# A change to a kernel

A Trainium2 kernel in raw Bass. Each change is traced through the code before it is run; then its result is given, and at the end why.

## The inputs

From the reference program:

~~~python
kernel_name = 'mk_audio_tower_d2_tok_audfeat1024_r4_10583d'
~~~

The reference program's inputs, by name, type and shape:

~~~text
x: float32 [64, 64, 256]
L0_tok_W1: float32 [1024, 256]
L0_tok_b1: float32 [256]
L0_tok_W2: float32 [256, 256]
L0_tok_b2: float32 [256]
L0_attn_w_q: float32 [256, 256]
L0_attn_w_k: float32 [256, 256]
L0_attn_w_v: float32 [256, 256]
L0_attn_w_o: float32 [256, 256]
L0_ffn_w_gate: float32 [256, 8]
L0_ffn_w_expert: float32 [256, 256]
L0_ffn_b_expert: float32 [256]
L1_attn_phazor_real: float32 [256]
L1_attn_phazor_imag: float32 [256]
L1_attn_phazor_init_real: float32 [256]
L1_attn_phazor_init_imag: float32 [256]
L1_attn_last_conv_real: float32 [256]
L1_attn_last_conv_imag: float32 [256]
L1_ffn_Wg: float32 [256, 8]
L1_ffn_W1: float32 [8, 256, 512]
L1_ffn_W2: float32 [8, 256, 512]
L1_ffn_W3: float32 [8, 512, 256]
~~~

## The kernel

This version passes the check below. Parts that the changes do not touch are left out, as marked.

~~~python
from contextlib import ExitStack
import concourse.bass as bass
from concourse import mybir
F32 = mybir.dt.float32
BF16 = mybir.dt.bfloat16
I32 = mybir.dt.int32
ALU = mybir.AluOpType
ACT = mybir.ActivationFunctionType
AX = mybir.AxisListType.X
def audio_tower_kernel(
    nc, x, W1, b1, W2, b2, w_q, w_k, w_v, w_o, w_gate, w_expert, b_expert,
    ph_re, ph_im, pi_re, pi_im, lc_re, lc_im, Wg, M1, M2, M3, out,
):
    P = 128
    B, V, T_IN = x.shape
    DM = W1.shape[1]
    CH = DM // P
    STRIDE = 8
    L = T_IN // STRIDE
    NTOK = B * L
    TILES = NTOK // P
    TS = 4
    STEPS = TILES // TS
    SB = B // STEPS
    SN = TS * P
    BT = P // L
# ... lines 27 to 30 left out
    E = w_gate.shape[1]
# ... lines 32 to 36 left out
    MAGIC = 12582912.0
# ... lines 38 to 47 left out
    HALVED = [FULL + n for n, kind in enumerate(ORDER) if kind == "T"]
# ... lines 49 to 54 left out
    assert L == 32 and BT == TS and HD == 16 and STEPS == 4 and SLOTS % 2 == 0 and FULL % 2 == 1
# ... lines 56 to 60 left out
    with ExitStack() as ctx:
        def sb(name, shape, dt=F32):
            return ctx.enter_context(nc.sbuf_tensor(name, shape, dt))
        def sem(name):
            return ctx.enter_context(nc.semaphore(name))
# ... lines 66 to 87 left out
        b1c = sb("b1c", [P, CH])
# ... lines 89 to 95 left out
        wm = sb("wm", [P, 4])
        wmi = sb("wmi", [P, 4])
        wsum = sb("wsum", [P, 4])
        H = sb("H", [P, TILES, DM])
# ... lines 100 to 111 left out
        KT = sb("KT", [P, TS, DBLK, 64])
# ... lines 113 to 119 left out
        VX_W = BT * TS * NH * VW
        W1s = part(M1s, VX_W, STRIDE * DM).rearrange("p (r d) -> p r d", r=STRIDE)
        h1T = part(M1s, VX_W + STRIDE * DM, CH * SN).rearrange("p (c n) -> p c n", c=CH)
        xin = part(M3s, 0, 2 * SB * T_IN).rearrange("p (u b t) -> p u b t", u=2, b=SB)
        xr = part(M2s, 0, 2 * STRIDE * SN).rearrange("p (u r b l) -> p u r b l", u=2, r=STRIDE, b=SB)
        xin_r = xin.rearrange("p u b (l r) -> p u r b l", r=STRIDE)
        RH = 3
        Vx = part(M1s, 0, BT * TS * NH * VW).rearrange("p (b t h n) -> p b t h n", b=BT, t=TS, h=NH)
        xT = part(x1, 0, CH * SN).rearrange("p (c n) -> p c n", c=CH)
        wraw = part(KT, 0, 4 * CH * DM).rearrange("p (w n) -> p w n", w=4)
# ... lines 130 to 133 left out
        biases = part(N3, 0, 2 * DM).rearrange("p (a d) -> p a d", a=2)
# ... lines 135 to 173 left out
        sv = sb("sv", [P, 20, CH])
        CT = sb("CT", [P, CH, L + 1])
        ST = sb("ST", [P, CH, L + 1])
        Wr = sb("Wr", [P, CH, L])
        Wi = sb("Wi", [P, CH, L])
        tmpT = sb("tmpT", [P, 4, CH, L])
# ... lines 180 to 200 left out
        bank = [psum[:, i, :] for i in range(8)]
        def banks(i):
            return psum[:, i:i + 2, :].rearrange("p a b -> p (a b)")
        d_w1, d_x0, d_x1, d_w2, d_b, d_att = (
            sem(n) for n in "d_w1 d_x0 d_x1 d_w2 d_b d_att".split())
        d_we, d_vec, d_moe, d_m3, d_vp = (
            sem(n) for n in "d_we d_vec d_moe d_m3 d_vp".split())
        d_xs = [sem(f"d_xs{i}") for i in range(STEPS)]
        d_copied, d_fetch0, d_fetch1, d_deliver, d_zero = (
            sem(n) for n in "d_copied d_fetch0 d_fetch1 d_deliver d_zero".split())
        d_acc = [sem(f"d_acc{i}") for i in range(STEPS)]
        v_gate_table, v_gate_slot, p_gate_table = (
            sem(n) for n in "v_gate_table v_gate_slot p_gate_table".split())
        g_const, g_pow, g_input_im, g_turned, v_state_re, v_state_im = (
            sem(n) for n in "g_const g_pow g_input_im g_turned v_state_re v_state_im".split())
        g_decay = sem("g_decay")
        v_tile, v_dst, v_ssm_added = (sem(n) for n in "v_tile v_dst v_ssm_added".split())
        v_chain, v_ask, v_batch_in, v_xq_rows, v_batch_att, v_oq_rows = (
            sem(n) for n in "v_chain v_ask v_batch_in v_xq_rows v_batch_att v_oq_rows".split())
        v_att_added, v_norm2, v_scales, v_qk, v_less_max, v_probsT = (
            sem(n) for n in "v_att_added v_norm2 v_scales v_qk v_less_max v_probsT".split())
        v_att_rows, v_abs_sum, v_ternary, v_ssm_out, v_mask = (
            sem(n) for n in "v_att_rows v_abs_sum v_ternary v_ssm_out v_mask".split())
        v_mask2, v_slot_expert, v_exp, v_gated, v_gate_in = (
            sem(n) for n in "v_mask2 v_slot_expert v_exp v_gated v_gate_in".split())
        v_logit_gap, v_norm3_in, v_norm4_in, v_columns_read, v_hot, v_row, v_src = (
            sem(n) for n in "v_logit_gap v_norm3_in v_norm4_in v_columns_read v_hot v_row v_src".split())
        v_kept, v_ffn_added, v_ranked, v_scan_in = (sem(n) for n in "v_kept v_ffn_added v_ranked v_scan_in".split())
        v_norm1_in, v_att_scale, a_norm1, a_att_quant, a_in_quant, a_norm2 = (
            sem(n) for n in "v_norm1_in v_att_scale a_norm1 a_att_quant a_in_quant a_norm2".split())
        p_abs_sum, p_ternaryT, p_layer1, p_layer2, p_batch_in, p_xqT = (
            sem(n) for n in "p_abs_sum p_ternaryT p_layer1 p_layer2 p_batch_in p_xqT".split())
        p_qkv, p_scores, p_values, p_batch_att, p_oqT, p_proj = (
            sem(n) for n in "p_qkv p_scores p_values p_batch_att p_oqT p_proj".split())
        p_norm2T, p_expert, p_places, p_places2, p_norm3T, p_ssm_rows = (
            sem(n) for n in "p_norm2T p_expert p_places p_places2 p_norm3T p_ssm_rows".split())
        p_norm4T, p_logits, p_slotT, p_up_h, p_up_g, p_actT = (
            sem(n) for n in "p_norm4T p_logits p_slotT p_up_h p_up_g p_actT".split())
        p_down, p_table = (
            sem(n) for n in "p_down p_table".split())
        a_norm3, a_norm4, a_ternaryT, a_pad, a_hidden, a_xqT = (
            sem(n) for n in "a_norm3 a_norm4 a_ternaryT a_pad a_hidden a_xqT".split())
        a_qkv, a_exp, a_oqT, a_norm2T, a_norm3T, a_norm4T = (
            sem(n) for n in "a_qkv a_exp a_oqT a_norm2T a_norm3T a_norm4T".split())
        a_pair_gate, a_gate, a_decay, a_slotT, a_silu, a_actT = (
# ... lines 246 to 253 stand in the diff
                eng.wait_ge(s, n)
        def done(slot, lag):
            return max(0, min(STEPS, slot - lag + 1))
        def together_of(i):
            return i - (D_LAG - B_LAG) + 1
        NORM2_ACT = 2
        def delivered(j):
            return 16 * (j + 1 + sum(h <= j for h in HALVED))
        def step_of(slot, lag):
            i = slot - lag
            return i if 0 <= i < STEPS else None
        LAGS = range(6)
        A_LAG, B_LAG, C_LAG, D_LAG, N_LAG, S_LAG = LAGS
        SLOTS_OF_STEPS = STEPS + C_LAG
        @block.sync
        def _(sp):
            w1_v = W1.rearrange("(v s r) d -> s v r d", s=2, r=STRIDE)
            xv = x.rearrange("b v t -> v b t")
            def load_x(i):
                s_x = (d_x0, d_x1)[i % 2]
# ... lines 274 to 282 stand in the diff
            sp.dma_start(W2s[:], W2.rearrange("(c p) d -> p c d", p=P)).then_inc(d_w2, 16)
            load_x(1)
            sp.dma_start(WE[:, :, 0:DM], w_expert.rearrange("(c p) d -> p c d", p=P)).then_inc(d_we, 16)
            sp.dma_start(WE[:, :, DM:], w_gate.rearrange("(c p) d -> p c d", p=P)).then_inc(d_we, 16)
            sp.dma_start(Wgs[:], Wg.rearrange("(c p) d -> p c d", p=P)).then_inc(d_we, 16)
            for i in range(2, STEPS):
                sp.wait_ge(a_plane, RH)
                wait(sp, a_sorted, i - 2)
                sp.wait_ge(v_plane, (STRIDE - RH) * (i - 1))
                load_x(i)
            sp.wait_ge(g_const, 20)
            sp.dma_start(acc[NTOK:NTOK + P, :], zeros).then_inc(d_zero, 16)
            for i in range(STEPS):
                sp.wait_ge(a_qkv, TS * (i + 1))
                if i > 0:
                    sp.wait_ge(p_values, BT * i)
                for b in range(BT):
                    for t in range(TS):
                        sp.dma_start(Vx[32 * t:32 * t + 32, b, t].rearrange("k h n -> k (h n)"),
                                     vtok[32 * b:32 * b + 32, t].rearrange("k h n -> k (h n)")).then_inc(d_vp, 16)
                if i == 1:
                    sp.wait_ge(a_sorted, STEPS - 1)
                    sp.wait_ge(v_plane, (STRIDE - RH) * STEPS)
                    sp.dma_start(M3s[:], M3.rearrange("e (c p) d -> p e c d", p=P)).then_inc(d_m3, 16)
                if i == 2:
                    sp.wait_ge(p_layer1, CH * STEPS)
                    sp.dma_start(M2s[:], M2.rearrange("e (c p) h -> p e c h", p=P)).then_inc(d_moe, 16)
            sp.wait_ge(p_values, BT * STEPS)
            sp.wait_ge(p_layer2, TS * STEPS)
            sp.dma_start(M1s[:], M1.rearrange("e (c p) h -> p e c h", p=P)).then_inc(d_moe, 16)
            for i in range(STEPS):
                sp.wait_ge(a_norm4, TS * (i + 1))
                sp.dma_start(xs_tiles[:, TS * i:TS * (i + 1), :], X4[i]).then_inc(d_xs[i], 16)
                sp.wait_ge(v_ssm_added, i + 1)
                sp.dma_start(acc_tiles[:, TS * i:TS * (i + 1), :], H[:, TS * i:TS * (i + 1), :]).then_inc(d_acc[i], 16)
            sp.wait_ge(d_deliver, delivered(MIXED - 1))
            sp.dma_start(out_rows.rearrange("(p r) d -> p (r d)", p=P),
                         acc[0:NTOK, :].rearrange("(p r) d -> p (r d)", p=P)).then_inc(d_copied, 16)
            sp.wait_ge(d_copied, 16)
            sp.wait_ge(d_deliver, delivered(SLOTS - 1))
        @block.gpsimd
        def _(pool):
# ... lines 325 to 327 left out
            for t, v in ((ident_b, 0.0), (ident, 0.0), (tri_b, 1.0), (batch_mean, 1.0 / L), (ones_e, 1.0),
# ... lines 329 to 340 left out
            bm = batch_mean[:].rearrange("p (a b) -> p a b", b=L)
            gp.affine_select(out=bm, in_=bm, compare_op=ALU.is_ge, fill=0.0, base=0,
                             pattern=[[-L, BT], [0, L]], channel_multiplier=1).then_inc(g_const, 1)
            pool.wait_ge(g_const, 17)
            gp.affine_select(out=bm, in_=bm, compare_op=ALU.is_ge, fill=0.0, base=L - 1,
                             pattern=[[L, BT], [0, L]], channel_multiplier=-1).then_inc(g_const, 1)
# ... lines 347 to 361 left out
            power(sv[:, 3, :], sv[:, 2, :])
            def cbl(u):
                return u.rearrange("p (c b l) -> p c b l", c=CH, l=L)
            def table(a):
                return a.rearrange("p c (a l) -> p c a l", a=1).to_broadcast([P, CH, SB, L])
# ... lines 367 to 370 left out
            def turn_re(i):
                uRs = uR[i % 2]
                pool.wait_ge(v_state_re, i + 1)
                gp.tensor_tensor(cbl(uRs), cbl(uRs), table(CT[:, :, 0:L]), ALU.mult).then_inc(g_turned, 1)
            def turn_im(i):
                pool.wait_ge(v_state_im, i + 1)
                gp.tensor_tensor(cbl(uI), cbl(uI), table(ST[:, :, 0:L]), ALU.mult).then_inc(g_turned, 1)
            for slot in range(SLOTS_OF_STEPS):
                iA, iB, iC, iD, iN, iS = (step_of(slot, lag) for lag in LAGS)
                if iA == 0:
                    pool.wait_ge(a_decay, 1)
                    gp.memset(RT, 0.0).then_inc(g_decay, 1)
                    pool.wait_ge(g_decay, 1)
                    rt = RT.rearrange("p (c b l) -> p c b l", c=CH, l=L)
                    for c in range(CH):
                        gp.tensor_scalar(rt[:, c, :, 1:L], rt[:, c, :, 1:L], sv[:, 4, c:c + 1], None, ALU.add
# ... lines 387 to 436 left out
            def deliver(j):
# ... lines 438 to 444 left out
                elif j < FULL:
                    to = acc[0:FIRST * P, :]
                elif j < MIXED:
# ... lines 448 to 472 left out
            for j in range(SLOTS):
                split = j - 1 in HALVED
                if split:
# ... lines 476 to 484 left out
                if j == 9:
                    rstd_norm4(3)
                if split:
                    deliver_high(j - 1)
                elif 0 < j <= MIXED:
                    deliver(j - 1)
                elif j > MIXED + 1:
                    deliver(j - 2)
            deliver(SLOTS - 2)
            deliver(SLOTS - 1)
        @block.scalar
# ... lines 496 to 524 stand in the diff
                    a.activation(Eb[:, b % 2], Eb[:, b % 2], ACT.Exp).then_inc(a_exp, 1)
            def gate_exp(i):
                act.wait_ge(v_gate_in, i + 1)
                a.activation(r0[:, 3], r0[:, 2], ACT.Exp).then_inc(a_gate, 1)
            def norm(S, i, rows, ready, signal):
                act.wait_ge(ready, i + 1)
                for t in range(TS):
                    a.activation(rows[:, t, :], H[:, TS * i + t, :], ACT.Identity, bias=S["am"][:, t:t + 1],
                                 scale=S["rstd"][:, t:t + 1]).then_inc(signal, 1)
            def att_columns(i):
                act.wait_ge(p_oqT, i + 1)
                wait(act, p_proj, TS * i)
                a.activation(oqT[:].rearrange("p c n -> p (c n)"), bank[3].bitcast(BF16), ACT.Copy).then_inc(a_oqT, 1)
            def att_quant(i):
                act.wait_ge(v_att_scale, i + 1)
                for t in range(TS):
                    r = a.activation(O[i % 2][:, t, :], O[i % 2][:, t, :], ACT.Copy, bias=MAGIC,
                                     scale=SD["s"][:, t:t + 1])
                r.then_inc(a_att_quant, 1)
            def norm2_rows(i):
                act.wait_ge(v_norm2, i + 1)
                for t in range(TS):
                    a.activation(O[i % 2][:, t, :], H[:, TS * i + t, :], ACT.Identity, bias=SD["am"][:, t:t + 1],
                                 scale=SD["rstd"][:, t:t + 1]).then_inc(a_norm2, 1)
            def norm2_columns(i):
                act.wait_ge(p_norm2T, i + 1)
                a.activation(xT.rearrange("p c n -> p (c n)"), banks(0), ACT.Copy).then_inc(a_norm2T, 1)
            def expert_rows(i, tiles=range(TS)):
                wait(act, v_ffn_added, i)
                for t in tiles:
                    act.wait_ge(p_expert, TS * i + t + 1)
                    a.activation(EO[:, t, :], bank[6 + t % 2][:, 0:DE], ACT.Copy).then_inc(a_expert, 1)
            def keys_masked(i):
                act.wait_ge(v_qk, i + 1)
                kT = ktok[:, 1, :].rearrange("p (t n k) -> p t n k", t=TS, n=DBLK)
                for h in range(2):
                    r = a.activation(KT[:, :, :, 32 * h:32 * (h + 1)], kT, ACT.Copy, scale=head_mask[:, h:h + 1])
                r.then_inc(a_k_masked, 1)
# ... lines 563 to 580 stand in the diff
                    gate_exp(iN)
                if together:
                    act.wait_ge(v_norm1_in, together_of(iB))
                    wait(act, p_expert, TS * done(slot - 1, D_LAG))
                    wait(act, v_xq_rows, iB)
                    for t in range(TS):
                        r = a.activation(x1[:, t, :], H[:, TS * iB + t, :], ACT.Identity, bias=nm1[:, t:t + 1],
                                         scale=SB1["rstd"][:, t:t + 1])
                    r.then_inc(a_norm1, 1)
                    att_quant(iD)
                elif iD is not None:
                    att_quant(iD)
                if iN is not None and (iN <= 1):
                    gate_exp(iN)
                if iC is not None and (together or iA is None):
                    exps(iC, range(0, 2))
                if together:
                    act.wait_ge(v_scales, iB + 1)
# ... lines 599 to 612 stand in the diff
                                     ).then_inc(a_ternaryT, 1)
                if iD is not None:
                    att_columns(iD)
                if iB is not None:
                    act.wait_ge(p_xqT, iB + 1)
                    wait(act, p_qkv, TS * iB)
                    a.activation(xqT[:].rearrange("p c n -> p (c n)"), bank[4].bitcast(BF16), ACT.Copy).then_inc(a_xqT, 1)
                if iA is not None and iA > 0:
                    hidden(1)
                if iC is not None and iN is None:
                    exps(iC, range(2, BT))
                if iA is not None and iC is not None:
                    embed(iA)
                if iB is not None:
# ... lines 627 to 631 left out
                    for t in range(TS):
                        act.wait_ge(p_qkv, TS * iB + t + 1)
                        qk = bank[(3, 5)[t % 2]]
                        a.activation(qtok[:, t, :], qk[:, 0:DM], ACT.Copy, scale=SB1["sw"][:, 0, t:t + 1])
                        a.activation(ktok[:, 0, DM * t:DM * (t + 1)], qk[:, DM:2 * DM], ACT.Copy,
                                     scale=SB1["sw"][:, 1, t:t + 1])
                        a.activation(vtok[:, t, :, 0:HD],
                                     bank[(2, 4)[t % 2]][:, 0:DM].rearrange("p (h d) -> p h d", d=HD),
                                     ACT.Copy, scale=SB1["sw"][:, 2, t:t + 1]).then_inc(a_qkv, 1)
                if iA is not None and iA > 0 and iC is None:
                    embed(iA)
                if iC is not None and iN is not None:
                    exps(iC, range(2, BT))
                if iN is not None:
# ... lines 646 to 650 left out
                    a.activation(xT3, banks(0), ACT.Copy).then_inc(a_norm3T, 1)
# ... lines 652 to 664 left out
            def norm4_columns(i):
                act.wait_ge(p_norm4T, i + 1)
                wait(act, p_logits, i)
                a.activation(x4T[i].rearrange("p c n -> p (c n)"), banks(0), ACT.Copy).then_inc(a_norm4T, 1)
            def table_rows(n):
                act.wait_ge(v_hot, n + 1)
                a.activation(tables[n][:, :, :, 1, :], in_slot[n], ACT.Copy, scale=row_p[:, 0:1]).then_inc(a_part, 1)
            def gap_exp(n, ts):
                act.wait_ge(v_logit_gap, n)
                a.activation(rs[:, 4, ts], rs[:, 3, ts], ACT.Exp).then_inc(a_pair_gate, 1)
# ... lines 675 to 692 left out
            a.activation(xT3, banks(4), ACT.Copy).then_inc(a_norm3T, 1)
# ... lines 694 to 698 left out
            def last_norm3_columns():
                act.wait_ge(p_norm3T, STEPS)
                act.wait_ge(v_columns_read, 1)
                for c in range(CH):
                    r = a.activation(xT3[:, SN * c:SN * (c + 1)], bank[(1, 7)[c]], ACT.Copy)
# ... lines 704 to 707 left out
            def late_norm4_columns(i):
                act.wait_ge(p_norm4T, i + 1)
                act.wait_ge(p_logits, i)
                for c in range(CH):
                    r = a.activation(x4T[i][:, c, :], bank[(1, 7)[c]], ACT.Copy)
                r.then_inc(a_norm4T, 1)
            def slot_rows(j, u):
                act.wait_ge(p_slotT, j + 1)
                a.activation(xrT[:, u].rearrange("p c n -> p (c n)"), bank[0][:, 0:DM], ACT.Copy).then_inc(a_slotT, 1)
# ... lines 717 to 719 left out
            def slot_act(j, u):
                act.wait_ge(p_actT, j + 1)
                a.activation(actT[:, u].rearrange("p c n -> p (c n)"), bank[4 + u], ACT.Copy).then_inc(a_actT, 1)
            def slot_out(j):
# ... lines 724 to 731 left out
                a.activation(yrow[:, j % 4, :], bank[6][:, 0:DM], ACT.Copy, scale=gate_slot[:, COLUMN[j]:COLUMN[j] + 1]
# ... lines 733 to 769 left out
        def _(dve):
            v = nc.vector
            chain = [0]
            def ln(ins):
                chain[0] += 1
                ins.then_inc(v_chain, 1)
                return chain[0]
            def own(n=None):
                dve.wait_ge(v_chain, chain[0] if n is None else n)
            asked = [0]
            def ask(ins):
                asked[0] += 1
# ... lines 782 to 800 stand in the diff
            ln(v.tensor_tensor(bias_rest, biases, hi, ALU.subtract))
            own()
            ln(v.tensor_copy(mid, bias_rest))
            ln(v.tensor_scalar(bias3[:], hi, ident[:, 0:1], None, ALU.mult))
            own()
            ln(v.tensor_tensor(bias_rest, bias_rest, mid, ALU.subtract))
# ... lines 807 to 812 stand in the diff
            ln(v.tensor_tensor(t[5], pr, pr, ALU.mult))
            ln(v.tensor_tensor(t[6], pim, pim, ALU.mult))
            ln(v.tensor_scalar(t[7], pr, -1.0, None, ALU.mult))
            ln(v.tensor_scalar(t[8], pim, -1.0, None, ALU.mult))
            own()
# ... lines 818 to 824 stand in the diff
            own()
            ln(v.tensor_tensor(t[9], t[9], t[10], ALU.add))
            own()
            ln(v.reciprocal(t[11], t[9]))
            own()
            ln(v.tensor_tensor(t[12], pr, t[11], ALU.mult))
            ln(v.tensor_tensor(t[13], pim, t[11], ALU.mult))
            own()
            ln(v.tensor_tensor(t[12], t[12], t[10], ALU.add))
            own()
            ln(v.tensor_tensor(t[14], t[12], t[12], ALU.mult))
# ... lines 836 to 853 stand in the diff
                ln(v.memset(CT[:, :, 0:1], 1.0))
                ln(v.memset(ST[:, :, 0:1], 0.0))
                ln(v.tensor_tensor(CT[:, :, 1:2], one(t[12]), one(t[3]), ALU.mult))
                ln(v.tensor_tensor(ST[:, :, 1:2], one(t[13]), one(t[3]), ALU.mult))
                own()
                n = 1
                while n < L:
                    cn = CT[:, :, n:n + 1].to_broadcast([P, CH, n])
                    sn = ST[:, :, n:n + 1].to_broadcast([P, CH, n])
                    q = [tmpT[:, k, :, 0:n] for k in range(4)]
                    ln(v.tensor_tensor(q[0], CT[:, :, 1:n + 1], cn, ALU.mult))
# ... lines 865 to 873 left out
                bc = lambda k: one(vec[:, k, :]).to_broadcast([P, CH, L])
                ln(v.tensor_tensor(q[0], CT[:, :, 0:L], bc(2), ALU.mult))
                ln(v.tensor_tensor(q[1], ST[:, :, 0:L], bc(3), ALU.mult))
                ln(v.tensor_tensor(q[2], CT[:, :, 0:L], bc(3), ALU.mult))
                ln(v.tensor_tensor(q[3], ST[:, :, 0:L], bc(2), ALU.mult))
# ... lines 879 to 891 left out
                dve.wait_ge(a_decay, 1)
                ln(v.tensor_tensor(t[18], t[14], t[4], ALU.mult))
                ln(v.scalar_tensor_tensor(t[19], t[16], -1.0, t[4], ALU.mult, ALU.mult))
            def norm_stats(S, rows, written=None):
                read = []
                for t_ in range(TS):
                    if written is not None and t_ < TS - 1:
                        own(written[t_])
                    elif written is not None:
# ... lines 901 to 911 left out
            def scales(S, rows, weights, signal, later=0):
                ln(v.tensor_reduce(S["am"][:], rows, AX, ALU.max, apply_absolute_value=True))
# ... lines 914 to 919 left out
                inverse = ln(v.reciprocal(S["s"][:], S["sa"][:]))
                for n_, (w_, extra) in enumerate(weights):
                    ln(v.tensor_scalar(S["sw"][:, n_, :], S["sa"][:], wm[:, w_:w_ + 1], extra, ALU.mult, ALU.mult))
# ... lines 923 to 926 left out
            def row_max(i, b):
                dve.wait_ge(p_scores, BT * i + b + 1)
                return ln(v.tensor_reduce(mx[:, b % 2, :], score_rows(b), AX, ALU.max))
            def less_max(i, b, found):
                own(found)
                wait(dve, v_probsT, BT * i + b - 1)
                m = mx[:, b % 2, :].rearrange("p (h a) -> p h a", a=1).to_broadcast([P, NH, 32])
# ... lines 934 to 945 left out
            te = lambda a_: a_.rearrange("p (t a) -> p t a", a=1).to_broadcast([P, a_.shape[-1], E])
            rw = lambda n_: rank_w[:].rearrange("p (a e) -> p a e", a=1).to_broadcast([P, n_, E])
            def best(logits, m, tie, oh, s1_, s2_):
                ln(v.tensor_reduce(m, logits, AX, ALU.max))
                own()
                chosen(logits, m, tie, oh, s1_, s2_)
            def chosen(logits, m, tie, oh, s1_, s2_):
# ... lines 953 to 957 left out
                ln(v.tensor_reduce(tie, s2_, AX, ALU.max))
# ... lines 959 to 961 left out
            cbl = lambda a_: a_.rearrange("p (c b l) -> p c b l", c=CH, l=L)
            tab = lambda a_: a_.rearrange("p c (a l) -> p c a l", a=1).to_broadcast([P, CH, SB, L])
            def top_expert(i):
# ... lines 965 to 967 left out
                own(ln(v.tensor_reduce(m, lg0, AX, ALU.max)))
# ... lines 969 to 972 left out
                own(ln(v.tensor_reduce(tie, r0[:, 1], AX, ALU.max)))
                v.tensor_tensor(mask_b[:, TS * i:TS * (i + 1), :], r0[:, 1], te(tie), ALU.is_equal).then_inc(v_mask, 1)
            def expert_gate(i, z):
# ... lines 976 to 980 left out
                ln(v.tensor_reduce(rg[:, 3, :], r0[:, 3], AX, ALU.add))
                dve.wait_ge(v_kept, i + 1)
                ln(v.tensor_reduce(rg[:, 2, :], r0[:, 4], AX, ALU.add))
                own()
                ln(v.reciprocal(rg[:, 4, :], rg[:, 3, :]))
# ... lines 986 to 988 left out
            def expert_part(i, tiles):
                return [ln(v.scalar_tensor_tensor(H[:, TS * i + t_, :], EO[:, t_, 0:DM], rg[:, 5, t_:t_ + 1],
                                                  H[:, TS * i + t_, :], ALU.mult, ALU.add)) for t_ in tiles]
            def expert_sum(i, added=()):
                added = list(added) + expert_part(i, range(len(added), TS - 1))
                t_ = TS - 1
                v.scalar_tensor_tensor(H[:, TS * i + t_, :], EO[:, t_, 0:DM], rg[:, 5, t_:t_ + 1], H[:, TS * i + t_, :],
                                       ALU.mult, ALU.add).then_inc(v_ffn_added, 1)
                norm_stats(SE, lambda t_: H[:, TS * i + t_, :], added + [(v_ffn_added, i + 1)])
# ... lines 998 to 1034 left out
            def state_angle(i):
                uRs = uR[i % 2]
                dve.wait_ge(v_state_re, i + 1)
                ln(v.tensor_tensor(cbl(uRs), cbl(uRs), tab(CT[:, :, 0:L]), ALU.mult))
                dve.wait_ge(v_state_im, i + 1)
                ln(v.tensor_tensor(cbl(uI), cbl(uI), tab(ST[:, :, 0:L]), ALU.mult))
# ... lines 1041 to 1044 left out
            def ssm_added(i, S, rows):
                dve.wait_ge(p_ssm_rows, i + 1)
                hh = H[:, TS * i:TS * (i + 1), :].rearrange("p t d -> p (t d)")
# ... lines 1048 to 1053 left out
                norm_stats(S, lambda t_: H[:, TS * i + t_, :])
# ... lines 1055 to 1084 left out
            def att_quant(i):
                dve.wait_ge(a_att_quant, i + 1)
                wait(dve, p_oqT, i)
                v.tensor_scalar(oq[:], O[i % 2][:], MAGIC, 127.0, ALU.subtract, ALU.min).then_inc(v_oq_rows, 1)
            def att_added(i):
                added = []
                for t_ in range(TS):
                    dve.wait_ge(p_proj, TS * i + 2 * (t_ // 2) + 2)
                    hrow = H[:, TS * i + t_, :]
# ... lines 1094 to 1098 left out
                norm_stats(SD, lambda t_: H[:, TS * i + t_, :], added + [(v_att_added, i + 1)])
                ask_rstd(SD)
            def att_norm2(i):
# ... lines 1102 to 1105 left out
                for t_ in range(TS):
                    r = v.tensor_scalar(O[i % 2][:, t_, :], H[:, TS * i + t_, :], SD["mv"][:, t_, 0:1],
                                        SD["rstd"][:, t_:t_ + 1], ALU.subtract, ALU.mult)
                r.then_inc(v_norm2, 1)
            def in_stats(i):
                dve.wait_ge(a_embed, i + 1)
                norm_stats(SB1, lambda t_: H[:, TS * i + t_, :])
# ... lines 1113 to 1121 left out
            def att_rows(i):
# ... lines 1123 to 1128 left out
                sums = [ln(v.reciprocal(recs[k], rows[k][:, :, :, HD:VW])) for k in range(4)]
                for k in range(4):
                    own(sums[k])
                    r = v.tensor_tensor(O[i % 2][:, :, HB * HD * k:HB * HD * (k + 1)].rearrange("p t (h d) -> p h t d", d=HD),
                                        rows[k][:, :, :, 0:HD], recs[k].to_broadcast([P, HB, TS, HD]), ALU.mult)
                r.then_inc(v_att_rows, 1)
                dve.wait_ge(v_att_rows, i + 1)
            for slot in range(SLOTS_OF_STEPS):
                iA, iB, iC, iD, iN, iS = (step_of(slot, lag) for lag in LAGS)
# ... lines 1138 to 1155 left out
                elif iB is not None:
# ... lines 1157 to 1164 left out
                if iB is not None:
                    if not together:
                        mean, r_ = SB1["mv"][:, :, 0], SB1["rstd"]
                        for t_ in range(TS):
                            ln(v.tensor_scalar(x1[:, t_, :], H[:, TS * iB + t_, :], mean[:, t_:t_ + 1],
# ... lines 1170 to 1177 left out
                    if not together:
                        dve.wait_ge(v_scales, iB + 1)
                        for t_ in range(TS):
                            ln(v.tensor_scalar(x1[:, t_, :], x1[:, t_, :], SB1["s"][:, t_:t_ + 1], MAGIC,
# ... lines 1182 to 1185 left out
                    dve.wait_ge(a_in_quant, together_of(iB))
                if iB is not None:
                    wait(dve, p_xqT, iB)
                    v.tensor_scalar(xq[:], x1[:], MAGIC, 127.0, ALU.subtract, ALU.min).then_inc(v_xq_rows, 1)
                if iN is not None:
                    expert_added(iN, bank[6])
                if iS is not None:
                    if iS == 0:
                        dve.wait_ge(a_k_masked, STEPS)
                        dve.wait_ge(g_decay, 1 + CH)
                    state_re(iS)
                if iC is not None:
# ... lines 1198 to 1204 stand in the diff
                if iN is not None:
                    answered()
                    minus_mean(SE, v_norm3_in)
                if iD is not None:
                    att_added(iD)
                if iS is not None:
                    state_im(iS)
                if iC is not None:
                    turn(iC, 2)
                    turn(iC, 3)
                if iD is not None:
                    att_norm2(iD)
                values_first = iA is not None and iC is not None
# ... lines 1218 to 1229 left out
            eb = lambda a_, n_: a_.rearrange("p (a e) -> p a e", a=1).to_broadcast([P, n_, E])
            kt = lambda a_, n_: a_.rearrange("p k (t a) -> p k t a", a=1).to_broadcast([P, 2, a_.shape[2], n_])
# ... lines 1232 to 1239 left out
            def top_one(lo, n, z):
# ... lines 1241 to 1244 left out
                ln(v.tensor_reduce(rs[:, 0, ts], fresh, AX, ALU.max))
# ... lines 1246 to 1257 left out
            def whole(out, counts, half, rows=P):
                own(ln(v.tensor_scalar(out, counts, half, rows * MAGIC, ALU.add, ALU.add)))
                own(ln(v.tensor_scalar(out, out, rows * MAGIC, 1.0 / rows, ALU.subtract, ALU.mult)))
            def first_slots(counts, n, ts):
# ... lines 1262 to 1278 left out
                pairs = ln(v.tensor_tensor(ra[:, 5:7, 0:n], ra[:, 0:2, 0:n], ra[:, 4:5, 0:n].to_broadcast([P, 2, n, E]),
# ... lines 1280 to 1282 left out
                own(pairs)
                where = ln(v.tensor_reduce(rs[:, 5:7, 0:n], ra[:, 5:7, 0:n], AX, ALU.add))
# ... lines 1285 to 1287 left out
                near = ln(v.tensor_scalar(slot_in[:, :, 0:n], rs[:, 5:7, 0:n], -(P - 1) / 2, P * MAGIC, ALU.add, ALU.add))
# ... lines 1289 to 1291 left out
                slots = ln(v.tensor_scalar(slot_in[:, :, 0:n], slot_in[:, :, 0:n], P * MAGIC, 1.0 / P,
# ... lines 1293 to 1384 left out
            def pair_slots(n, halves=False):
                ln(v.tensor_tensor(ra[:, 5:7, 0:n], ra[:, 0:2, 0:n], ra[:, 4:5, 0:n].to_broadcast([P, 2, n, E]), ALU.mult))
                own()
                ln(v.tensor_reduce(rs[:, 5:7, 0:n], ra[:, 5:7, 0:n], AX, ALU.add))
# ... lines 1389 to 1392 left out
            def spread_halves(n):
# ... lines 1394 to 1397 left out
                own(ln(v.tensor_scalar(half, low, HP * MAGIC, None, ALU.add)))
                own(ln(v.scalar_tensor_tensor(half, half, -HP * MAGIC, first, ALU.add, ALU.add)))
                own(ln(v.tensor_tensor(at, at, half, ALU.add)))
            def slots_hot(which, tiles, n, s):
                v.tensor_tensor(in_slot[which], kt(s[:, :, 0:tiles], n),
                                slot_no[:, 0:n].rearrange("p (k t s) -> p k t s", k=1, t=1).to_broadcast([P, 2, tiles, n]),
# ... lines 1404 to 1413 left out
            def rows_hot(i):
                v.tensor_tensor(in_row[i], kt(row_of[:, :, TS * i:TS * (i + 1)], P),
                                row_no[:].rearrange("p (k t s) -> p k t s", k=1, t=1).to_broadcast([P, 2, TS, P]),
                                ALU.is_equal).then_inc(v_row, 1)
            def experts_of(which, lo, n, ends):
                ln(v.tensor_tensor(cmp[which][:, 0:n], eb(ends, n),
                                   slot_no[:, 0:n].rearrange("p (s a) -> p s a", a=1).to_broadcast([P, n, E]), ALU.is_le))
                own()
                ln(v.tensor_reduce(exf[:, lo:lo + n], cmp[which][:, 0:n], AX, ALU.add))
# ... lines 1423 to 1432 left out
            def token_of(z, lo, n):
                f = [src_f[:, k, lo:lo + n] for k in range(3)]
                ln(v.tensor_reduce(f[1], z[:, 0:2 * n].rearrange("p (w s) -> p s w", w=2), AX, ALU.add))
# ... lines 1436 to 1447 left out
            def pair_first(ts):
                return ln(v.reciprocal(gates[:, 0, ts], rs[:, 7, ts]))
# ... lines 1450 to 1475 left out
            def slot_gates(which, lo, n, z):
                dve.wait_ge(p_gate_table, which + 1)
                v.tensor_reduce(gate_slot[:, lo:lo + n], z[:, 0:3 * n].rearrange("p (m s) -> p s m", m=3), AX, ALU.add
# ... lines 1479 to 1592 left out
            slot_gates(2, FULL, REST, bank[7])
            with dve.Fori(0, REST // 2) as t_:
                slot_gate(2 * t_ + FULL + 1, 0)
                slot_gate(2 * t_ + FULL + 2, 1)
        @block.tensor
        def _(pe):
            mm = nc.tensor.matmul
            tr = nc.tensor.transpose
            def keep_busy(n, z):
                for _ in range(n):
                    mm(z, ident_b[:], bias3[:].rearrange("p a d -> p (a d)"), start=True, stop=True)
            def layer1(i, c, lo=0, hi=STRIDE):
# ... lines 1605 to 1613 stand in the diff
                        pe.wait_ge(a_plane, r + 1)
                    elif c == 0 and r == 0:
                        pe.wait_ge(a_sorted, i)
                    last = mm(bank[6 + c], W1s[:, r, P * c:P * (c + 1)],
                              xr[:, i % 2, r].rearrange("p b l -> p (b l)"),
                              start=(n == 0), stop=(n == STRIDE - 1))
                if hi == STRIDE:
                    last.then_inc(p_layer1, 1)
            def layer2(i):
                pe.wait_ge(a_hidden, CH * (i + 1))
                if i == 0:
                    pe.wait_ge(d_w2, 16)
                    pe.wait_ge(v_biases, 1)
                for t in range(TS):
# ... lines 1628 to 1630 left out
                    mm(z, ones_b[:], bias3[:, 0, :], start=False, stop=True).then_inc(p_layer2, 1)
# ... lines 1632 to 1684 left out
            def places0(i, to):
# ... lines 1686 to 1690 left out
                for n in range(here):
                    mm(z, ones_b[:], mk[:, n:n + 1, :].to_broadcast([P, TS, E]), start=False, stop=False)
                for t in range(TS - 1):
                    last = mm(z[:, t + 1:TS, :], ones_b[:], mk[:, here + t:here + t + 1, :].to_broadcast([P, TS - 1 - t, E]),
# ... lines 1695 to 1745 left out
            def qkv(i, slot):
                pe.wait_ge(a_xqT, i + 1)
                if slot < STEPS:
                    wait(pe, v_att_rows, done(slot, C_LAG))
                else:
                    wait(pe, a_oqT, done(slot, D_LAG))
                pe.wait_ge(v_xq_rows, i + 1)
                for t in range(TS):
                    wait(pe, a_qkv, TS * i + t - 1)
                    for c in range(CH):
                        mm(bank[(3, 5)[t % 2]], xqT[:, c, P * t:P * (t + 1)],
                           WT[:, c, 0:2, :].rearrange("p w d -> p (w d)"), start=(c == 0), stop=(c == CH - 1))
                    for c in range(CH):
                        last = mm(bank[(2, 4)[t % 2]][:, 0:DM], xqT[:, c, P * t:P * (t + 1)],
# ... lines 1760 to 1766 stand in the diff
            pe.wait_ge(g_const, 19)
            pe.wait_ge(v_abs_sum, 1)
            mm(bank[2][:, 0:4], ones[:], wsum[:], start=True, stop=True).then_inc(p_abs_sum, 1)
            layer1(0, 1)
            layer2(0)
            pe.wait_ge(v_ternary, 1)
            for c in range(CH):
                for w in range(4):
                    for o in range(CH):
                        last = tr(bank[4 + c].bitcast(BF16)[:, DM * w + P * o:DM * w + P * (o + 1)],
                                  wter[:, w, o, P * c:P * (c + 1)], ident_b[:])
# ... lines 1778 to 1826 left out
            pe.wait_ge(a_embed, STEPS)
            expert_rows(0)
            for slot in range(STEPS, SLOTS_OF_STEPS):
                iA, iB, iC, iD, iN, iS = (step_of(slot, lag) for lag in LAGS)
# ... lines 1831 to 1870 left out
            def places2(n, lo, hi, counted, z):
                pe.wait_ge(v_mask2, n + 1)
                w = hi - lo + counted
                zt = z[:, 0:w * E].rearrange("p (t e) -> p t e", e=E)
                mm(zt, tri_b[:], mask2[:, lo:lo + w, :], start=True, stop=False)
                for t in range(lo + w - 1):
                    here = max(t + 1, lo)
                    last = mm(zt[:, here - lo:w, :], ones_b[:], mask2[:, t:t + 1, :].to_broadcast([P, lo + w - here, E]),
# ... lines 1879 to 2070 left out
~~~

## The check

Each version is built for the chip and then run in the instruction-level simulator with its race detector on. The run must end, and the outputs must be finite and agree with the reference within bounds. A version can fail by a data race, a semaphore race, a deadlock, NaN or inf, wrong values, a read of memory that it has not written, or a refusal by the build. The simulator fills memory that was never written with NaN and refuses most reads of bytes that still belong to an earlier tile.

## Change 1, to the kernel above

~~~diff
--- before.py
+++ after.py
@@ -246,8 +246,8 @@
             sem(n) for n in "a_pair_gate a_gate a_decay a_slotT a_silu a_actT".split())
         a_slot_out, a_embed, a_expert, a_k_masked, a_part = (
             sem(n) for n in "a_slot_out a_embed a_expert a_k_masked a_part".split())
-        a_sorted, v_biases, a_plane, v_plane = (
-            sem(n) for n in "a_sorted v_biases a_plane v_plane".split())
+        a_sorted, v_biases, a_plane, v_plane, v_weight_scale, a_weights, d_b1 = (
+            sem(n) for n in "a_sorted v_biases a_plane v_plane v_weight_scale a_weights d_b1".split())
         block = ctx.enter_context(nc.Block())
         def wait(eng, s, n):
             if n > 0:
@@ -274,9 +274,10 @@
                 sp.dma_start(xin[0:64, i % 2], xv[:, SB * i:SB * (i + 1), :]).then_inc(s_x, 16)
                 sp.dma_start(xin[64:128, i % 2, :, 0:T_IN - STRIDE],
                              xv[:, SB * i:SB * (i + 1), STRIDE:T_IN]).then_inc(s_x, 16)
-            load_x(0)
-            for s in range(2):
-                sp.dma_start(W1s[64 * s:64 * s + 64], w1_v[s]).then_inc(d_w1, 16)
+            sp.dma_start(xin[0:64, 0], xv[:, 0:SB, :]).then_inc(d_x0, 16)
+            for lo, hi in ((RH, STRIDE), (0, RH)):
+                for s in range(2):
+                    sp.dma_start(W1s[64 * s:64 * s + 64, lo:hi], w1_v[s][:, lo:hi, :]).then_inc(d_w1, 16)
             for n, w in enumerate((w_q, w_k, w_v, w_o)):
                 sp.dma_start(wraw[:, n, :].rearrange("p (c i) -> p c i", c=CH),
                              w.rearrange("(c p) i -> p c i", p=P)).then_inc(d_att, 16)
@@ -496,29 +497,31 @@
         def _(act):
             a = nc.scalar
             def pad(i):
-                act.wait_ge((d_x0, d_x1)[i % 2], 32 * (i // 2 + 1))
+                act.wait_ge((d_x0, d_x1)[i % 2], 32 * ((i + 1) // 2) + (16 if i % 2 == 0 else 0))
                 a.activation(xin[64:128, i % 2, :, T_IN - STRIDE:T_IN],
                              xin[64:128, i % 2, :, T_IN - STRIDE - 1:T_IN - STRIDE].to_broadcast([64, SB, STRIDE]),
                              ACT.Copy).then_inc(a_pad, 1)
+            def sort_first():
+                act.wait_ge(d_x0, 16)
+                a.activation(xr[64:128, 0, :, :, L - 1],
+                             xin[0:64, 0, :, T_IN - 1:T_IN].rearrange("p b (r t) -> p r b t", r=1)
+                             .to_broadcast([64, STRIDE, SB, 1]).rearrange("p r b t -> p r (b t)"),
+                             ACT.Copy).then_inc(a_pad, 1)
+                for r in range(RH):
+                    a.activation(xr[0:64, 0, r], xin_r[0:64, 0, r], ACT.Copy)
+                    a.activation(xr[64:128, 0, r, :, 0:L - 1], xin_r[0:64, 0, r, :, 1:L], ACT.Copy).then_inc(a_plane, 1)
             def sort_x(i):
                 act.wait_ge(a_pad, i + 1)
-                if i == 0:
-                    for r in range(RH):
-                        a.activation(xr[:, 0, r], xin_r[:, 0, r], ACT.Copy).then_inc(a_plane, 1)
-                    return
                 wait(act, p_layer1, CH * (i - 1))
                 a.activation(xr[:, i % 2, 0:RH], xin_r[:, i % 2, 0:RH], ACT.Copy).then_inc(a_sorted, 1)
+            act.dma_start(biases[:, 0, :], b2.partition_broadcast(P)).then_inc(d_b, 16)
+            act.dma_start(biases[:, 1, :], b_expert.partition_broadcast(P)).then_inc(d_b, 16)
             for n, v in enumerate((ph_re, ph_im, pi_re, pi_im, lc_re, lc_im)):
                 act.dma_start(vec[:, n, :], v.rearrange("(c p) -> p c", p=P),
                               allow_slow_non_contiguous=True).then_inc(d_vec, 16)
-            act.dma_start(b1c[:], b1.rearrange("(c p) -> p c", p=P), allow_slow_non_contiguous=True).then_inc(d_b, 16)
-            act.dma_start(biases[:, 0, :], b2.partition_broadcast(P)).then_inc(d_b, 16)
-            act.dma_start(biases[:, 1, :], b_expert.partition_broadcast(P)).then_inc(d_b, 16)
-            pad(0)
-            sort_x(0)
-            act.wait_ge(v_exp, 1)
-            a.activation(sv[:, 4, :], sv[:, 5, :], ACT.Exp, scale=-1.0).then_inc(a_decay, 1)
-            act.wait_ge(d_b, 48)
+            act.dma_start(b1c[:], b1.rearrange("(c p) -> p c", p=P), allow_slow_non_contiguous=True).then_inc(d_b1, 16)
+            sort_first()
+            act.wait_ge(d_b1, 16)
             def exps(i, batches):
                 for b in batches:
                     act.wait_ge(v_less_max, BT * i + b + 1)
@@ -563,18 +566,36 @@
             for slot in range(SLOTS_OF_STEPS):
                 iA, iB, iC, iD, iN, iS = (step_of(slot, lag) for lag in LAGS)
                 together = iB is not None and iD is not None
+                def embed(i, pairs=range(2)):
+                    for k in pairs:
+                        act.wait_ge(p_layer2, TS * i + 2 * (k + 1))
+                        r = a.activation(H[:, TS * i + 2 * k:TS * i + 2 * k + 2, :].rearrange("p t d -> p (t d)"),
+                                         bank[6 + k], ACT.Copy)
+                    if pairs[-1] == 1:
+                        r.then_inc(a_embed, 1)
                 def hidden(c):
                     act.wait_ge(p_layer1, CH * iA + c + 1)
                     wait(act, p_layer2, TS * iA)
                     a.activation(h1T[:, c, :], bank[6 + c], ACT.Relu, bias=b1c[:, c:c + 1]).then_inc(a_hidden, 1)
-                if iA is not None:
+                if iA == 0:
+                    hidden(0)
+                    act.wait_ge(v_weight_scale, 1)
+                    for w in range(4):
+                        r = a.activation(wraw[:, w, :], wraw[:, w, :], ACT.Copy, bias=MAGIC, scale=wmi[:, w:w + 1])
+                    r.then_inc(a_weights, 1)
+                    hidden(1)
+                    act.wait_ge(v_exp, 1)
+                    a.activation(sv[:, 4, :], sv[:, 5, :], ACT.Exp, scale=-1.0).then_inc(a_decay, 1)
+                    embed(0, range(0, 1))
+                    pad(1)
+                    embed(0, range(1, 2))
+                    sort_x(1)
+                elif iA is not None:
                     if iA + 1 < STEPS:
                         pad(iA + 1)
                     if iC is not None and not together:
                         exps(iC, range(0, 2))
                     hidden(0)
-                    if iA == 0:
-                        hidden(1)
                     if iA + 1 < STEPS:
                         sort_x(iA + 1)
                 if iN is not None and not (iN <= 1):
@@ -599,14 +620,7 @@
                     for t in range(TS):
                         r = a.activation(x1[:, t, :], x1[:, t, :], ACT.Copy, bias=MAGIC, scale=SB1["s"][:, t:t + 1])
                     r.then_inc(a_in_quant, 1)
-                def embed(i):
-                    for k in range(2):
-                        act.wait_ge(p_layer2, TS * i + 2 * (k + 1))
-                        r = a.activation(H[:, TS * i + 2 * k:TS * i + 2 * k + 2, :].rearrange("p t d -> p (t d)"),
-                                         bank[6 + k], ACT.Copy)
-                    r.then_inc(a_embed, 1)
                 if iA == 0:
-                    embed(0)
                     for c in range(CH):
                         act.wait_ge(p_ternaryT, c + 1)
                         a.activation(WT[:, c].rearrange("p w d -> p (w d)"), bank[4 + c].bitcast(BF16), ACT.Copy
@@ -782,19 +796,22 @@
                 ins.then_inc(v_ask, 1)
             def answered(later=0):
                 dve.wait_ge(g_pow, asked[0] - later)
+            def sort_first():
+                dve.wait_ge(d_x0, 16)
+                for r in range(RH, STRIDE):
+                    v.tensor_copy(xr[0:64, 0, r], xin_r[0:64, 0, r])
+                    v.tensor_copy(xr[64:128, 0, r, :, 0:L - 1], xin_r[0:64, 0, r, :, 1:L]).then_inc(v_plane, 1)
             def sort_x(i):
                 dve.wait_ge(a_pad, i + 1)
                 wait(dve, p_layer1, CH * (i - 1))
                 for r in range(RH, STRIDE):
                     v.tensor_copy(xr[:, i % 2, r], xin_r[:, i % 2, r]).then_inc(v_plane, 1)
-            sort_x(0)
+            sort_first()
             dve.wait_ge(g_const, 17)
             ln(v.tensor_reduce(head_sum[:], ident[:].rearrange("p (b d) -> p b d", d=HD), AX, ALU.add))
             own()
             ln(v.tensor_reduce(head_mask[:], head_sum[:].rearrange("p (n h) -> p h n", h=2), AX, ALU.add))
-            dve.wait_ge(d_att, 64)
-            v.tensor_reduce(wsum[:], wraw, AX, ALU.add, apply_absolute_value=True).then_inc(v_abs_sum, 1)
-            dve.wait_ge(d_b, 48)
+            dve.wait_ge(d_b, 32)
             hi, mid = bias_part[:, 0], bias_part[:, 1]
             ln(v.tensor_copy(hi, biases))
             own()
@@ -807,6 +824,8 @@
             ln(v.scalar_tensor_tensor(bias3[:], mid, ident[:, 1:2], bias3[:], ALU.mult, ALU.add))
             own()
             v.scalar_tensor_tensor(bias3[:], bias_rest, ident[:, 2:3], bias3[:], ALU.mult, ALU.add).then_inc(v_biases, 1)
+            dve.wait_ge(d_att, 64)
+            v.tensor_reduce(wsum[:], wraw, AX, ALU.add, apply_absolute_value=True).then_inc(v_abs_sum, 1)
             dve.wait_ge(d_vec, 96)
             pr, pim = vec[:, 0, :], vec[:, 1, :]
             t = [sv[:, k, :] for k in range(20)]
@@ -818,7 +837,9 @@
             v.tensor_tensor(t[5], t[5], t[6], ALU.add).then_inc(v_exp, 1)
             ln(v.tensor_tensor(t[7], t[7], pr, ALU.max))
             ln(v.tensor_tensor(t[8], t[8], pim, ALU.max))
-            own()
+            dve.wait_ge(p_abs_sum, 1)
+            own(ln(v.tensor_scalar(wm[:], bank[2][:, 0:4], 1.0 / (DM * DM), 1e-5, ALU.mult, ALU.max)))
+            v.reciprocal(wmi[:], wm[:]).then_inc(v_weight_scale, 1)
             ln(v.tensor_tensor(t[9], t[7], t[8], ALU.max))
             own()
             ln(v.tensor_scalar(t[10], t[9], 0.0, None, ALU.is_equal))
@@ -836,18 +857,12 @@
             ln(v.tensor_tensor(t[15], t[13], t[13], ALU.mult))
             own()
             ask(v.tensor_tensor(t[2], t[14], t[15], ALU.add))
-            dve.wait_ge(p_abs_sum, 1)
-            ln(v.tensor_scalar(wm[:], bank[2][:, 0:4], 1.0 / (DM * DM), 1e-5, ALU.mult, ALU.max))
-            own()
-            ln(v.reciprocal(wmi[:], wm[:]))
-            own()
-            for w in range(4):
-                ln(v.tensor_scalar(wraw[:, w, :], wraw[:, w, :], wmi[:, w:w + 1], MAGIC, ALU.mult, ALU.add))
-            own()
+            dve.wait_ge(a_weights, 1)
             allw = wraw.rearrange("p w n -> p (w n)")
             ln(v.tensor_scalar(allw, allw, MAGIC, 1.0, ALU.subtract, ALU.min))
             own()
             v.tensor_scalar(wter.rearrange("p w c n -> p (w c n)"), allw, -1.0, None, ALU.max).then_inc(v_ternary, 1)
+            sort_x(1)
             one = lambda a_: a_.rearrange("p (c a) -> p c a", a=1)
             def ssm_tables():
                 answered()
@@ -1198,7 +1213,7 @@
                     turn(iC, 0)
                     turn(iC, 1)
                     minus_max_pair(iC, 2)
-                if iA is not None and iA + 1 < STEPS:
+                if iA is not None and 0 < iA < STEPS - 1:
                     sort_x(iA + 1)
                 if iB == 0:
                     ssm_tables()
@@ -1605,9 +1620,12 @@
                 if c == 0 and lo == 0:
                     if i == 0:
                         pe.wait_ge(d_w1, 32)
+                        pe.wait_ge(a_pad, 1)
                     wait(pe, a_embed, i)
                 order = list(range(RH, STRIDE)) + list(range(RH))
                 for n, r in list(enumerate(order))[lo:hi]:
+                    if c == 0 and i == 0 and r == 0:
+                        pe.wait_ge(d_w1, 64)
                     if c == 0 and r >= RH:
                         pe.wait_ge(v_plane, (STRIDE - RH) * i + r - RH + 1)
                     elif c == 0 and i == 0:
@@ -1760,7 +1778,7 @@
                                   WT[:, c, 2, :], start=(c == 0), stop=(c == CH - 1))
                     last.then_inc(p_qkv, 1)
             pe.wait_ge(g_const, 8)
-            pe.wait_ge(d_x0, 32)
+            pe.wait_ge(d_x0, 16)
             for _ in range(52):
                 mm(bank[2][:, 0:P], ones_b[:], ones_b[:], start=True, stop=True)
             layer1(0, 0)
~~~

### Trace

1. Hunks in order.
- Semaphores: adds `v_weight_scale`, `a_weights`, `d_b1`.
- SP: `load_x(0)` becomes one DMA to `xin[0:64, 0]`; the two W1 DMAs become four on `d_w1`, split at plane RH=3.
- ACT setup: new `pad` threshold, new `sort_first`; bias DMAs reordered, b1 moved to `d_b1`; decay exp moved.
- ACT slot 0: `embed` takes pairs; weight scaling moves here; `pad(1)` and `sort_x(1)` fall between the `embed` parts.
- DVE: `sort_first`; `d_b` 32; abs-sum after the biases; `wm`/`wmi` earlier; `sort_x(1)` moved to setup.
- PE: waits on `a_pad` 1, `d_w1` 32 and then 64, `d_x0` 16.

2. Sizes. L=32, BT=4, TS=4 and STEPS=4 give TILES=16, B=64, SB=16, SN=512 and T_IN=256.

3. Do the `d_x0` counts add up? Load 0 gives 16, load 2 raises it to 48, and `d_x1` gets 32 then 64. `pad(1)`: 32·1+0=32. `pad(2)`: 32·1+16=48. `pad(3)`: 32·2+0=64. Each is the full total. Load 2 is issued only after `a_plane` 3 and `v_plane` 5, both produced after waits on `d_x0` 16, so no early increment can stand in for load 0.

4. Is the new sorting the same data? Formerly `xin[64+v, t]` held x[v, t+8], with the last 8 columns equal to x[T-1]. Now `xin_r[0:64, 0, r, :, 1:L]` at l gives x[8(l+1)+r] for l=0..30, and column 31 gets x[255] for all 8 planes. The shapes are [64,8,16] on both sides. ACT covers r=0..2, DVE r=3..7, and the edge activation covers column 31 of every plane. Values match.

5. Are those bytes ordered before PE reads them? `layer1(0, 0)` has c=0, lo=0, i=0, so it reaches `pe.wait_ge(a_pad, 1)`, then `v_plane` 1..5 for r=3..7 and `a_plane` 1..3 for r=0..2. The first copy of each pair has no increment, but it precedes the incrementing one on a strict FIFO engine, a pattern also used by `r.then_inc(a_norm1, 1)`. DVE and ACT write disjoint columns. These accesses have one input each, so the Vector hazard of two SBUF inputs in different quadrants does not arise; the output starting at partition 64 is a legal quadrant start.

6. Can slot 0 deadlock? ACT: `hidden(0)` needs `p_layer1` 1, then `v_weight_scale`. DVE reaches that after sorting, biases (`d_b` 32), `v_abs_sum`, `v_exp` and `p_abs_sum`. PE does `layer1(0, 0)`, then `v_abs_sum` and `p_abs_sum`, with no need of ACT beyond the planes. ACT then gives `a_weights`, `hidden(1)` (after `layer1(0, 1)`) and the decay. PE `layer2(0)` needs `a_hidden` 2 and `v_biases`, both reached. `embed` pair 0 needs `p_layer2` 2, `pad(1)` needs `d_x1` 32, and DVE `sort_x(1)` needs `a_pad` 2. No cycle appears in the printed lines.

7. Are the weight buffers ordered? `own(ln(...wm...))` waits for the whole chain, which covers t[7] and t[8] in place of the removed `own()`. `wmi` is signalled by `v_weight_scale` before ACT uses it as scale; `wraw` is read by DVE only after `a_weights` 1. `a.activation(..., ACT.Copy, bias=MAGIC, scale=wmi[:, w:w + 1])` has the same form as `att_quant`.

8. Do the split biases hold? `d_b` has exactly two DMAs and DVE waits 32; `d_b1` has one and ACT waits 16. Both are full counts, so a wait implies all the data landed.

9. Does `d_w1` hold equally? SP issues, with no wait between them:
`for lo, hi in ((RH, STRIDE), (0, RH)):` / `for s in range(2):` / `.then_inc(d_w1, 16)`.
So DMA 1 and 2 carry planes 3..7 for partitions 0-63 and 64-127, and DMA 3 and 4 carry planes 0..2. The total is 64. PE does `pe.wait_ge(d_w1, 32)` before matmul r=3, and `pe.wait_ge(d_w1, 64)` only at r=0.

10. Which increments can meet 32? All four DMAs can be in flight at once. The Trainium skill's DMA page states that completion is not FIFO per issuing engine, and that with two DMAs in flight on one semaphore a wait for the earlier one's count can pass on the later one's increments; it asks for one semaphore per in-flight slot. Here DMA 3 (or 4), which moves 3 planes against 5, can contribute part of the 32 while DMA 2 is still writing `W1s[64:128, 3:8]`. Then PE's first matmul, which reads `W1s[:, 3, 0:128]` on all 128 partitions, is unprotected.

11. Does something else order it? Before that matmul PE waits on `d_x0` 16, `a_pad` 1 and `v_plane` 1. These follow the x DMA, not the W1 DMAs. SP has no wait between the second and third W1 DMA. Nothing closes the question. In the old code 32 was the full total of two DMAs, so it was sound; a partial threshold is what the change introduces.

12. The remaining places. `layer1(0, 1)` follows the 64 wait on PE and is safe. DVE `if iA is not None and 0 < iA < STEPS - 1` leaves sorts 2 and 3, with `v_plane` totals 5, 10, 15, 20 as SP expects.

13. Ranking. Values, counts and progress otherwise hold. The fault is the wait `d_w1 >= 32`, which increments from different DMAs can satisfy. It exists on every schedule as an ambiguous wait, and precedes any actual data race or NaN read of W1s that depends on timing. The forecast is a semaphore race at PE's first `layer1`; the doubt is whether the simulator treats DMAs of one queue as finishing in order.

Verdict before the run: it fails with a semaphore race (chance of passing: 15 in 100).

### Result

The version failed with a semaphore race.

~~~text
SemaphoreRace: PE (I-3038) waits for semaphore $100 d_w1 >= 32, which can be met by SP (I-53) (incremented it to 16), SP (I-54) (incremented it to 32) and also by SP (I-55) (incremented it to 48), SP (I-56) (incremented it to 64): on hardware the wait may pass after either.
~~~

## Trying a fix

Steps 9 to 11 found it, and step 10 names the mechanism: PE (I-3038) waits for `d_w1 >= 32`, and SP (I-55) and (I-56), the planes 0..2, can stand in for SP (I-53) or (I-54). Each pair needs its own semaphore and its full count.

~~~diff
--- before.py
+++ after.py
@@ -247,6 +247,6 @@
         a_slot_out, a_embed, a_expert, a_k_masked, a_part = (
             sem(n) for n in "a_slot_out a_embed a_expert a_k_masked a_part".split())
-        a_sorted, v_biases, a_plane, v_plane, v_weight_scale, a_weights, d_b1 = (
-            sem(n) for n in "a_sorted v_biases a_plane v_plane v_weight_scale a_weights d_b1".split())
+        a_sorted, v_biases, a_plane, v_plane, v_weight_scale, a_weights, d_b1, d_w1_low = (
+            sem(n) for n in "a_sorted v_biases a_plane v_plane v_weight_scale a_weights d_b1 d_w1_low".split())
         block = ctx.enter_context(nc.Block())
         def wait(eng, s, n):
@@ -276,7 +276,7 @@
                              xv[:, SB * i:SB * (i + 1), STRIDE:T_IN]).then_inc(s_x, 16)
             sp.dma_start(xin[0:64, 0], xv[:, 0:SB, :]).then_inc(d_x0, 16)
-            for lo, hi in ((RH, STRIDE), (0, RH)):
+            for landed, lo, hi in ((d_w1, RH, STRIDE), (d_w1_low, 0, RH)):
                 for s in range(2):
-                    sp.dma_start(W1s[64 * s:64 * s + 64, lo:hi], w1_v[s][:, lo:hi, :]).then_inc(d_w1, 16)
+                    sp.dma_start(W1s[64 * s:64 * s + 64, lo:hi], w1_v[s][:, lo:hi, :]).then_inc(landed, 16)
             for n, w in enumerate((w_q, w_k, w_v, w_o)):
                 sp.dma_start(wraw[:, n, :].rearrange("p (c i) -> p c i", c=CH),
@@ -1626,5 +1626,5 @@
                 for n, r in list(enumerate(order))[lo:hi]:
                     if c == 0 and i == 0 and r == 0:
-                        pe.wait_ge(d_w1, 64)
+                        pe.wait_ge(d_w1_low, 32)
                     if c == 0 and r >= RH:
                         pe.wait_ge(v_plane, (STRIDE - RH) * i + r - RH + 1)
~~~

`d_w1` now ends at 32 with planes 3..7 and `d_w1_low` at 32 with planes 0..2, so each PE wait takes a full total, and the wait before r=0 also covers `layer1(0, 1)`. One semaphore is added. PE's `d_x0` wait of 16 is safe, since load 2 follows engines that waited for load 0. A left-out `d_w1` wait or a fault hidden by this early stop is the remaining risk. Chance of passing: 86 in 100.

The patched version passed the check.

The run confirms that with `d_w1` and `d_w1_low` each ending at 32 the whole check passes; the patched version was not run on a chip. The patch cures the fault: each of PE's two W1 waits now takes the full total of its own pair. No order between the DMAs is added, and the early start on planes 3 to 7 is kept; the cost is one more semaphore. The printed lines show no other place to mend.

## Why change 1 failed

The deciding rule is in the Trainium skill's DMA page: completion is not FIFO per issuing engine, and when two DMAs in flight share a semaphore, a wait can pass on the later one's increments. While all four W1 DMAs may be in flight, a wait for part of their total therefore does not say which of them landed. In the kernel before change 1, the two W1 DMAs made 32 the full count.

A chip is exposed too: PE could read planes of `W1s` still being written (not run).

The trace in hindsight. The forecast was right. Steps 9 and 10 decided it, and step 11 ruled out another ordering. Recounted: `d_x0` 16 then 48, `d_x1` 32 then 64, `d_b` 32 and `d_b1` 16 hold. PE's wait for `d_x0` 16 is safe although load 2 later raises the count: that load is ordered after ACT and DVE have waited for load 0.

Step 1 is wrong on one point: only `pad(1)` falls between the two `embed` parts, since `sort_x(1)` comes after `embed(0, range(1, 2))`. Step 7's words that DVE reads `wraw` only after `a_weights` 1 hold for the scaled values alone, since the abs-sum `v.tensor_reduce(wsum[:], wraw, ...)` reads the raw weights earlier. Neither point touches the forecast.

Step 13's doubt, whether the simulator treats DMAs of one queue as finishing in order, is settled by the message: it does not for this wait. The patched version keeps the rest of change 1, so the sorting, weight scaling and slot 0 order of steps 4 to 8 passed the check together; no run tested any of them alone. Step 6 spoke only for printed lines.

To carry over. When a load is split into several unordered DMAs on one semaphore, check that every wait on it asks for the full total of the DMAs that may be in flight. For a smaller count, give the awaited DMAs their own semaphore, or order the later DMAs after the wait or after the increments that it counts, as load 2 is on `d_x0`.
